# A change to a kernel

A Trainium2 kernel in raw Bass. Each change is traced through the code before it is run; then its result is given, and at the end why.

## The inputs

From the reference program:

~~~python
kernel_name = 'mk_xattn_seq_d4_seqx_r8_5d1ffe'
~~~

The reference program's inputs, by name, type and shape:

~~~text
x: float32 [64, 64, 256]
ctx_2048: float32 [64, 64, 256]
mask_BxS2_bf1: bool [64, 64]
L0_xattn_Wn: float32 [64, 64]
L0_xattn_bn: float32 [64]
L0_xattn_Wm: float32 [64, 64]
L0_xattn_bm: float32 [64]
L0_xattn_Wl: float32 [64, 64]
L0_xattn_bl: float32 [64]
L0_xattn_Wo: float32 [64, 64]
L0_xattn_bo: float32 [64]
L1_xattn_Wq: float32 [256, 256]
L1_xattn_Wk: float32 [256, 256]
L1_xattn_Wv: float32 [256, 256]
L1_xattn_Wo: float32 [256, 256]
L1_xattn_ln_gamma: float32 [256]
L1_xattn_ln_beta: float32 [256]
L1_xattn_gate: float32 [1]
L2_xattn_Wq: float32 [256, 256]
L2_xattn_Wk: float32 [256, 256]
L2_xattn_Wv: float32 [256, 256]
L2_xattn_Wo: float32 [256, 256]
L2_xattn_ln_gamma: float32 [256]
L2_xattn_ln_beta: float32 [256]
L2_xattn_gate: float32 [1]
L3_xattn_w_q: float32 [256, 256]
L3_xattn_w_k: float32 [256, 256]
L3_xattn_w_v: float32 [256, 256]
L3_xattn_w_o: float32 [256, 256]
L3_xattn_alpha: float32 []
~~~

## The kernel

This version passes the check below. Parts that the changes do not touch are left out, as marked.

~~~python
from contextlib import ExitStack
import concourse.bass as bass
from concourse import mybir
F32 = mybir.dt.float32
F32R = mybir.dt.float32r
U8 = mybir.dt.uint8
ALU = mybir.AluOpType
ACT = mybir.ActivationFunctionType
AX_X = mybir.AxisListType.X
P = 128
B, C, D = 64, 64, 256
NH, HD = 16, 16
GB = 8
NG = B // GB
NP = GB // 2
TOK = GB * C
HALF = TOK // 2
NK = D // P
NJ = NH // 2
EPS = 1e-5
VW = HD + 1
V0W = C + 1
NS = 3 + 2 * NK + 3
PE_ORDER = """
# ... lines 25 to 29 left out
ACT_ORDER = """
# ... lines 31 to 34 left out
DVE_ORDER = """
# ... lines 36 to 39 left out
PE_FIRST = """
# ... lines 41 to 44 left out
ACT_FIRST = """
# ... lines 46 to 48 left out
DVE_FIRST = """
# ... lines 50 to 52 left out
AHEAD = ("H", 0), ("H", 1), ("L", 0), ("L", 1), ("Q1", 0)
NEXT = ("xT", "cT", "nT", "Mn", "Mm", "V0", "K1", "ST", "MV")
# ... lines 55 to 58 left out
        first, last = index.split("-") if "-" in index else (index, index)
        attends = name[0] in "SXTA" and name[1:].isdigit()
        if not front and (name in NEXT or attends and name[1:] == "0"):
# ... lines 62 to 72 left out
def front_order():
    return [("P", n, i) for n in ("xT", "cT", "nT", "Mn", "Mm", "V0", "K1") for i in range(2)]
def build(nc, x, ctx_in, mask, w, cst, out):
    PE_STEPS, PE_LAST = steps(PE_ORDER, True), steps(PE_ORDER, False)
    ACT_STEPS, ACT_LAST = steps(ACT_ORDER, True), steps(ACT_ORDER, False)
    DVE_STEPS, DVE_LAST = steps(DVE_ORDER, True), steps(DVE_ORDER, False)
    PE_PROLOGUE, ACT_PROLOGUE, DVE_PROLOGUE = steps(PE_FIRST, True), steps(ACT_FIRST, True), steps(DVE_FIRST, True)
    FRONT = front_order()
    EARLY = FRONT + [("P", "Q1", 0)]
    SPLIT_WEIGHTS = [s for s in ACT_PROLOGUE if s[0] == "P" and s not in EARLY and (s[1][0] == "W" and s[1][1] in "qkv" or s[1] in ("Wo1", "Wo2", "M3", "VW3"))]
    def fills_of(order):
        fills = []
        for step in order:
            kind, l, i = (step + (0,))[:3]
            if kind == "P" or kind == "S" or kind == "A" and (l or i % 2 == 0):
                fills.append(step + (0,))
            elif kind == "T":
                fills += [step + (c,) for c in range(2 if l in (1, 2) else 1)]
        banks = {f: n % 8 for n, f in enumerate(fills)}
        nth = {f: n // 8 + 1 for n, f in enumerate(fills)}
        return banks, nth, [list(banks.values()).count(b) for b in range(8)]
    BANK, NTH, PER = fills_of(PE_STEPS)
    BANK_LAST, NTH_LAST, _ = fills_of(PE_LAST)
    BANK_PRO, NTH_PRO, PRO_FILLS = fills_of(PE_PROLOGUE)
    def slots_of(order):
        units = [s for s in order if s[0] == "T" and (s[1] == 0 and s[2] % 2 == 0 or s[1] in (1, 2))]
        return {(l, i // 2 if l == 0 else i): n % 2 for n, (_, l, i) in enumerate(units)}
    SLOT, SLOT_LAST, SLOT_PRO = slots_of(PE_STEPS), slots_of(PE_LAST), slots_of(PE_PROLOGUE)
    def slot(g, l, u, last):
        return (SLOT_PRO if g is None else SLOT_LAST if last else SLOT)[l, u]
    def rows_of(order):
        return {s[1:]: n % 8 for n, s in enumerate(s for s in order if s[0] == "X" and s[1] < 3)}
    ROW, ROW_LAST, ROW_PRO = rows_of(ACT_STEPS), rows_of(ACT_LAST), rows_of(ACT_PROLOGUE)
    def exp_row(g, l, i, last):
        return (ROW_PRO if g is None else ROW_LAST if last else ROW)[l, i]
    def ahead(g, per):
        return 0 if g is None else per * g + per
    def fill(g, step, last, c=0):
        f = step + (c,)
        if g is None:
            return BANK_PRO[f], NTH_PRO[f]
        banks, nth = (BANK_LAST, NTH_LAST) if last else (BANK, NTH)
        return banks[f], g * PER[banks[f]] + (PRO_FILLS[banks[f]] + nth[f])
    def released(bk, n):
        return n + PER[bk]
    with ExitStack() as stack:
        def sb(name, shape, dt=F32):
            return stack.enter_context(nc.sbuf_tensor(name, shape, dt))
        def pair_of(name, shape):
            return sb(name + "_hi", shape, F32R), sb(name + "_lo", shape, F32R)
        def sem(name):
            return stack.enter_context(nc.semaphore(name))
        def bank(name):
            return stack.enter_context(nc.psum_tensor(name, [P, 512], F32))
# ... lines 127 to 134 left out
        kbd = [sb(f"kbd{l}", [P, NK, GB, 2, C]) for l in (1, 2)]
# ... lines 136 to 184 left out
        v_bias_row = [kv_product[:, 2 * l, 0, :] for l in range(2)]
        w0_raw = scratch[:, 10].rearrange("p (i c) -> p i c", i=4)
        beta_row = scratch[:, 11:13]
        v2 = [sb(f"v2_{l}", [P, GB, NJ, 2, VW]) for l in (1, 2)]
        queries = work[:, 12:14, :]
        negmax = sb("negmax", [P, 2, NJ])
        negmax0 = sb("negmax0", [P, GB, 2])
        shifted = sb("shifted", [P, 2, 512])
        wo3T = shifted[:, :, 0:D]
        probs = work[:, 0:8, :]
        probsT = work[:, 8:12, :]
        recip = sb("recip", [P, 2, NH])
# ... lines 197 to 209 left out
        def half_of(t, h):
            return t[:].rearrange("f k (p q c) -> f q k p c", p=NP, q=2)[:, h]
        def turned_pairs(t, h):
            return t[:].rearrange("f k (i q m) -> f q k i m", i=2, q=2)[:, h]
        def by_double_pairs(o):
            return o[:].rearrange("f (k i m) -> f k i m", k=NK, i=2)
        def pair_at(n):
            return 2 * (n % 2) + n // 2
        def batch_of(i):
            p = pair_at(i // 2)
            return 4 * (p % 2) + 2 * (i % 2) + p // 2
        def following(g):
            return 0 if g is None else g + 1
        def by_pairs(o):
            return o[:].rearrange("f (k p c) -> f k p c", k=NK, p=NP)
# ... lines 225 to 230 left out
        cleared, w0_ready = sem("cleared"), sem("w0_ready")
        mask_ready, mix_col_ready, mask_sum_ready = sem("mask_ready"), sem("mix_col_ready"), sem("mask_sum_ready")
        tanh_ready, bl_ready = sem("tanh_ready"), sem("bl_ready")
        pool_held, sp_held, dve_held, act_held, pe_held = sem("pool_held"), sem("sp_held"), sem("dve_held"), sem("act_held"), sem("pe_held")
        mask_set = sem("mask_set")
# ... lines 236 to 239 left out
        half_ready = sem("half_ready")
        norm_bias_ready, x_normed = sem("norm_bias_ready"), sem("x_normed")
        m_hi, ctx_hi, kv_ready = sem("m_hi"), sem("ctx_hi"), sem("kv_ready")
        own_bias_ready, ident_ready, keys_ready = sem("own_bias_ready"), sem("ident_ready"), sem("keys_ready")
        bias_step, o_product_ready = sem("bias_step"), sem("o_product_ready")
        rowmax0, recip0_ready = sem("rowmax0"), sem("recip0_ready")
        rowmax, exps, recip_ready, scaled, state_hi, state_split = sem("rowmax"), sem("exps"), sem("recip_ready"), sem("scaled"), sem("state_hi"), sem("state_split")
# ... lines 247 to 253 left out
        def w_in(m):
            return m.rearrange("(k p) h -> p k h", p=P)
        @blk.sync
        def _(sp):
            def hold(signal, n):
                sp.wait_ge(signal, n)
                sp.sem_inc(sp_held, 1)
            def load_group(g):
                sp.dma_start(x_raw[:], x_g[g]).then_inc(group_loaded, 16)
                sp.dma_start(c_raw[:], c_g[g]).then_inc(group_loaded, 16)
                sp.dma_start(mrow_u8[:].rearrange("r p k -> r (p k)"),
                             m_g[g].unsqueeze(0).broadcast_to([P, TOK])).then_inc(group_loaded, 16)
            def prefetch(g):
                for f in FRONT[:12]:
                    bk, n = fill(g, f, False)
                    hold(full[bk], n)
                hold(normed, 1 if g is None else g + 2)
                hold(mix_ready, 1 if g is None else g + 2)
                load_group(1 if g is None else g + 2)
            def store(g, last):
                for q in range(2):
                    bk, n = fill(g, ("P", "PV", q), last)
                    hold(freed[bk], released(bk, n))
                    sp.dma_start(y_g[g, q], result[:].rearrange("t (p q) h -> t q p h", q=2)[:, q]).then_inc(stored, 16)
                sp.wait_ge(stored, 32 * g + 32)
                sp.sem_inc(result_free, 1)
# ... lines 280 to 301 left out
        def _(pe):
            def split_product(o, lhs, rhs, first, last):
                (lh, ll), (rh, rl) = lhs, rhs
                pe.matmul(o, lh, rh, start=first, stop=False)
                pe.matmul(o, lh, rl, start=False, stop=False)
                return pe.matmul(o, ll, rh, start=False, stop=last)
            def cut(hl, *index):
                return hl[0][index], hl[1][index]
            ALL = slice(None)
            def features_by_tokens(o, wname, m, operand):
                for k in range(NK):
                    mm_ = split_product(o, cut(wT[wname], ALL, k, slice(P * m, P * m + P)), cut(operand, ALL, k, ALL),
                                        k == 0, k == NK - 1)
                return mm_
            def half_group(o, wname, operand):
                for m in range(NK):
                    mm_ = features_by_tokens(o[:, HALF * m:HALF * m + HALF], wname, m, operand)
                return mm_
            def tokens_by_features(o, operand, wname, p):
                for k in range(NK):
                    mm_ = split_product(o, cut(operand, ALL, k, slice(P * p, P * p + P)), cut(wT[wname], ALL, k, ALL),
                                        k == 0, k == NK - 1)
                return mm_
            def wait_banks(g, last, filling, consumed=(), front=()):
                at = None if g is None else 0
                need = {}
                for f, before in ([(filling, 1)] if filling else []) + [(f, 0) for f in consumed]:
                    bk, n = fill(at, f[:3], last, *f[3:])
                    need[bk] = max(need.get(bk, 0), released(bk, n - before))
                for f in front:
                    bk, n = fill(at, f, False)
                    if g == 0:
                        bk, n = fill(None, f, False)
                        n = released(bk, n)
                    need[bk] = max(need.get(bk, 0), n)
                for bk, n in need.items():
                    pe.wait_ge(freed[bk], n if g is None else g * PER[bk] + n)
            def start_fill(g, step, last, c=0, consumed=(), front=()):
                wait_banks(g, last, step + (c,), consumed, front)
                bk, _ = fill(g, step, last, c)
                return psum[bk], full[bk]
            def fronts(*names):
                return [("P", name, i) for name in names for i in range(2)]
            def front_halves(g, name, banks, signals):
                if name == "xT" and g is not None:
                    pe.wait_ge(group_loaded, g * 48 + 96)
                pe.sem_inc(pe_held, 1)
                for n in range(NK * NP):
                    k, p = n // NP, n % NP
                    for h in range(2):
                        rows = slice(C * h, C * h + C)
                        mm_ = pe.transpose(banks[h][:, C * n:C * n + C], (x_raw if name == "xT" else c_raw)[rows, p, P * k:P * k + P],
                                           ident[rows, rows])
                        if n == NK * NP - 1:
                            mm_.then_inc(signals[h], 1)
# ... lines 357 to 369 left out
            def value_quarters(banks, signals):
                for p in range(NP):
                    for s in range(2):
                        for f in range(2):
                            for h in range(2):
                                rows = slice(C * h, C * h + C)
                                mm_ = pe.matmul(banks[h][C * f:C * f + C, (2 * p + s) * C:(2 * p + s + 1) * C],
                                                c_raw[rows, p, P * s + C * f:P * s + C * f + C], wv0[rows, rows], start=True, stop=True)
                                if p == NP - 1 and s and f:
                                    mm_.then_inc(signals[h], 1)
            def proj_step(g, step, last):
                _, name, i = step
                if name in ("xT", "cT", "nT", "Mn", "Mm", "V0") and i:
                    return
                if name == "PV" and i:
                    return
                used = {"O1": [("P", "AT1", i)], "O2": [("P", "AT2", i)], "PV": [("T", 3, 0), ("T", 3, 1)]}.get(name, [])
                if name in ("AT1", "AT2"):
                    used = [("A", int(name[2]), 2 * i + q) for q in range(2)]
                if g is None and name in ("Mn", "Mm", "V0"):
                    used = [("P", "W0" if name == "V0" else "W0T", 0)]
                if name == "K1":
# ... lines 392 to 395 left out
                if g is None and name in ("xT", "cT", "V0"):
                    pe.wait_ge(group_loaded, 48)
                if g is None and name == "V0":
                    pe.wait_ge(cleared, 3)
                if name in ("xT", "cT"):
                    front_halves(g, name, (o, o2), (signal, signal2))
                    return
# ... lines 403 to 431 left out
                elif name in ("Q1", "Q2"):
                    l = int(name[1])
                    pe.wait_ge(state_split, 4 * (following(g) if name == "Q1" and i == 0 else g) + (2 * l - 1 + i))
                    mm_ = half_group(o, f"q{l}", state_hl)
                elif name in ("AT1", "AT2"):
# ... lines 437 to 510 left out
            def scores_step(g, step, last):
# ... lines 512 to 516 left out
                    used = fronts("Mn", "Mm")
                elif l < 3 and l:
                    if l == 1 and i == 0:
                        front = [("P", "Q1", 0)]
                    else:
                        used = [("P", f"Q{l}", i // 4)]
                    if l == 2 and i == 0:
# ... lines 524 to 536 left out
                                    mm_.then_inc(done, 1)
                    return
                elif l < 3:
                    if l == 1 and i == 0:
                        pe.wait_ge(keys_ready, g + 1)
                    strips = [(o, signal)] + [start_fill(g, ("S", l, i + r), last) for r in range(1, 4)]
                    for n in range(2 * NK):
                        p, k = n // NK, n % NK
# ... lines 545 to 559 left out
                                                start=k == 0, stop=k == NK - 1)
                mm_.then_inc(signal, 1)
            def turn_halves(banks, signals, blocks):
                pe.sem_inc(pe_held, 1)
                for n, src in enumerate(blocks):
                    for h in range(2):
                        rows = slice(C * h, C * h + C)
                        mm_ = pe.transpose(banks[h][:, C * n:C * n + C], src[rows], ident[rows, rows])
                        if n == len(blocks) - 1:
                            mm_.then_inc(signals[h], 1)
            def turn_step(g, step, last):
                _, l, i = step
                if l == 0:
                    if i % 2:
                        return
                    o, signal = start_fill(g, step, last, consumed=[("S", 0, i)])
                    o2, signal2 = start_fill(g, ("T", 0, i + 1), last, consumed=[("S", 0, i + 1)])
                    turn_halves((o, o2), (signal, signal2),
                                [probs[:, exp_row(g, 0, n, last), D * u + P * s:D * u + P * s + P]
                                 for n in (i, i + 1) for s in range(2) for u in range(2)])
                elif l < 3:
                    o, signal = start_fill(g, step, last)
                    o2, signal2 = start_fill(g, step, last, 1)
                    pe.wait_ge(exps, 18 * g + (8 * (l - 1) + 4 * (i // 2) + 4))
                    turn_halves((o, o2), (signal, signal2),
                                [probs[:, exp_row(g, l, 4 * (i // 2) + r, last), D * (i % 2) + P * k:D * (i % 2) + P * k + P]
                                 for k in range(NK) for r in range(4)])
                else:
                    o, signal = start_fill(g, step, last)
                    pe.wait_ge(exps, 18 * g + (17 + i))
                    pe.transpose(o[:, 0:P], probs3[:, 2 * i:2 * i + 2, :].rearrange("t q s -> t (q s)"), ident).then_inc(signal, 1)
            def weighted_step(g, step, last):
                _, l, i = step
                used, front = [("T", l, i, 0), ("T", l, i, 1)] if l else [("T", 0, n, 0) for n in (i, i + 1) if i % 2 == 0], ()
                if l and i % 2 == 0:
                    used.append(("P", f"V{l}", i // 2))
                elif i == 0:
                    used += fronts("V0", "xT")
                at = 2 * slot(g, l, i if l else i // 2, last)
                first = step if l or i % 2 == 0 else ("A", 0, i - 1)
                if first == step:
                    o, signal = start_fill(g, step, last, consumed=used, front=front)
                else:
                    wait_banks(g, last, None, consumed=used)
                    bk, _ = fill(g, first, last)
                    o, signal = psum[bk], full[bk]
                if l == 0:
                    for u in range(2):
                        cols = slice((2 * (i % 2) + u) * V0W, (2 * (i % 2) + u + 1) * V0W)
                        for s in range(2):
                            for q in range(2):
                                t0 = D * (i % 2) + P * s + C * u
                                mm_ = pe.matmul(o[C * q:C * q + C, cols], probsT[:, at + q, t0:t0 + C], v0[:, batch_of(i), s, :],
                                                start=s == 0, stop=s == 1)
                    if i % 2:
                        mm_.then_inc(signal, 1)
                    return
                for j in range(NJ):
                    for c in range(2):
                        mm_ = pe.matmul(o[C * c:C * c + C, 2 * VW * j:2 * VW * (j + 1)], probsT[:, at + c, C * j:C * j + C],
                                        v2[l - 1][:, 2 * i + c, j].rearrange("k q v -> k (q v)"), start=True, stop=True)
                mm_.then_inc(signal, 1)
            def iteration(g, last):
                for step in (PE_LAST if last else PE_STEPS):
                    if step[0] == "P":
                        proj_step(g, step, last)
                    elif step[0] == "S":
                        scores_step(g, step, last)
                    elif step[0] == "T":
                        turn_step(g, step, last)
                    elif step[0] == "A":
                        weighted_step(g, step, last)
# ... lines 632 to 648 left out
        def _(act):
            def filled(g, step, last, c=0):
                bk, n = fill(g, step, last, c)
                act.wait_ge(full[bk], n)
                return psum[bk], freed[bk]
            def proj_step(g, step, last):
                _, name, i = step
                if name == "xT":
                    o, free = filled(g, step, last)
                    act.activation(half_of(xT, i), by_pairs(o), ACT.Copy).then_inc(free, 1)
                elif name in ("cT", "nT"):
                    o, _ = filled(g, step, last)
                    if name == "cT":
                        act.activation(turned_pairs(cT[0], i), by_double_pairs(o), ACT.Copy).then_inc(ctx_hi, 1)
                    else:
                        act.activation(half_of(nT[0], i), by_pairs(o), ACT.Copy).then_inc(ctx_hi, 1)
                elif name in ("Mn", "Mm"):
                    o, free = filled(g, step, last)
                    if g is None:
                        bc, nc_ = fill(None, ("P", "GT", 0), False)
                        act.wait_ge(freed[bc], released(bc, nc_))
                    dst, col = (mn, 0) if name == "Mn" else (mm, 1)
                    act.activation(dst[0][:, 2 * i:2 * i + 2, :], o[:].rearrange("c (q t) -> c q t", q=2), ACT.Identity,
                                   bias=w0_cols[:, col:col + 1]).then_inc(m_hi, 1)
                elif name in ("K1", "K2"):
                    o, free = filled(g, step, last)
                    l = int(name[1])
                    for h in range(2):
                        ins = act.activation(kbd[l - 1][:, i, :, h, :], o[:].rearrange("p (b s) -> p b s", s=C), ACT.Identity,
                                             scale=parity[:, h:h + 1], bias=own_bias[:, l - 1, h, i:i + 1])
                    ins.then_inc(free, 1)
                    if l == 1 and i:
                        bk, n = fill(g, step, last)
                        act.wait_ge(free, released(bk, n))
                        act.sem_inc(keys_ready, 1)
                elif name in ("V1", "V2"):
                    o, free = filled(g, step, last)
                    values = v2[int(name[1]) - 1][:, 4 * i:4 * i + 4].rearrange("k (p c) j q v -> k c q p j v", c=2)
                    for c in range(2):
                        for q in range(2):
                            ins = act.activation(values[C * q:C * q + C, c, q, :, :, 0:HD],
                                                 o[C * c:C * c + C, :].rearrange("k (p j q v) -> k q p j v", p=2, q=2, v=HD)[:, q], ACT.Copy)
                    ins.then_inc(free, 1)
                elif name == "K3":
                    o, free = filled(g, step, last)
                    act.activation(k3T[:, i, :], o[:], ACT.Copy).then_inc(free, 1)
                elif name == "V3":
                    o, free = filled(g, step, last)
                    act.activation(v3[:, i, :, :], o[:].rearrange("s (b h) -> s b h", b=2), ACT.Copy).then_inc(free, 1)
                elif name in ("Q1", "Q2"):
                    o, free = filled(g, step, last)
                    act.activation(queries[:, :, HALF * i:HALF * i + HALF], o[:].rearrange("p (k t) -> p k t", k=NK),
                                   ACT.Copy).then_inc(free, 1)
                elif name in ("AT1", "AT2"):
                    o, _ = filled(g, step, last)
                    act.activation(attnT[0][:].rearrange("f k (p t) -> f p k t", p=2),
                                   o[:].rearrange("f (p k t) -> f p k t", p=2, k=NK), ACT.Copy).then_inc(attn_hi, 1)
                elif name == "XN":
                    o, free = filled(g, step, last)
                    act.activation(result[:, 2 * i:2 * i + 2, :], o[:].rearrange("s (q h) -> s q h", q=2), ACT.Copy).then_inc(free, 1)
            def state_high(g, n, last):
                if n < 2:
                    bk, nth = fill(g, ("A", 0, 4 * n + 2), last)
                    act.wait_ge(freed[bk], released(bk, nth))
                else:
                    bk, nth = fill(g, ("P", "O1", n - 2), last)
                    act.wait_ge(freed[bk], released(bk, nth))
                half = slice(HALF * (n % 2), HALF * (n % 2) + HALF)
                act.activation(state_hl[0][:], (state_in if n < 2 else state)[:, :, half], ACT.Copy).then_inc(state_hi, 1)
            def set_mask(g):
                act.wait_ge(mask_turned, 1)
                act.sem_inc(act_held, 1)
                act.activation(group_mask[:].rearrange("k (p c) -> k p c", c=2), mask_keys[:, bass.ds(NP * g, NP), :], ACT.Copy).then_inc(mask_set, 1)
            def exp_step(g, step, last):
                _, l, i = step
# ... lines 724 to 729 left out
                    ins.then_inc(freed[bk], 1)
                elif l < 3:
                    act.wait_ge(freed[bk], released(bk, n))
                    act.activation(probs[:, exp_row(g, l, i, last), :], shifted[:, i % 2, :], ACT.Exp).then_inc(exps, 1)
                else:
                    act.wait_ge(freed[bk], released(bk, n))
                    act.activation(probs3[:, 2 * i:2 * i + 2, :], shifted[:, i, 0:P].rearrange("t (q k) -> t q k", q=2),
                                   ACT.Exp).then_inc(exps, 1)
            def turn_step(g, step, last):
                _, l, i = step
                for c in range(2 if l in (1, 2) else 1):
                    o, free = filled(g, step, last, c)
                    at = 2 * slot(g, l, i // 2 if l == 0 else i, last) + (i % 2 if l == 0 else c) if l < 3 else None
                    if l in (1, 2):
                        if l == 1 and i == 0 and c == 0:
                            act.wait_ge(mask_set, g + 1)
                        act.activation(probsT[:, at, :], o[:], ACT.Copy, scale=group_mask[:, 2 * i + c:2 * i + c + 1]).then_inc(free, 1)
                    elif l == 0:
                        act.activation(probsT[:, at, :], o[:], ACT.Copy).then_inc(free, 1)
                    else:
                        act.activation(probs3T[:, i, :], o[:, 0:P], ACT.Copy).then_inc(free, 1)
            def weight_step(step):
                name = step[1]
# ... lines 753 to 756 left out
                if name in ("VB1", "VB2"):
                    act.activation(v_bias_row[int(name[2]) - 1], o[:, 0:D], ACT.Copy).then_inc(free, 1)
                elif name == "Wo3T":
                    act.activation(wo3T, v, ACT.Identity, scale=gates[:, 2:3]).then_inc(free, 1)
                elif name == "M3":
                    act.activation(wT["k3"][0][:], v, ACT.Copy, scale=D ** -0.5).then_inc(w_hi, 1)
                elif name == "VW3":
                    act.activation(wT["v3"][0][:], v, ACT.Copy).then_inc(w_hi, 1)
                else:
                    which, l = name[1], int(name[2])
                    if which == "o":
                        act.activation(wT[which + name[2]][0][:], v, ACT.Identity, scale=tgates[:, l - 1:l]).then_inc(w_hi, 1)
                    elif which == "q":
                        act.activation(wT[which + name[2]][0][:], v, ACT.Copy).then_inc(w_hi, 1)
                    else:
                        for k in range(NK):
# ... lines 773 to 775 left out
            def iteration(g, last):
                for step in (ACT_LAST if last else ACT_STEPS):
                    if step[0] == "P":
                        proj_step(g, step, last)
                    elif step[0] == "SC":
                        set_mask(g)
                    elif step[0] == "H":
                        state_high(g, step[1], last)
                    elif step[0] == "X":
                        exp_step(g, step, last)
                    elif step[0] == "T":
                        turn_step(g, step, last)
            def normalise_rows(part):
                act.wait_ge(norm_bias_ready, 1)
                if part:
                    act.wait_ge(mix_ready, 1)
                src, dst = ((x_raw, x_norm), (c_raw, c_norm))[part]
                for n in range(NP):
                    t = NP * part + n
                    ins = act.activation(dst[:, n, :], src[:, n, :], ACT.Identity, scale=rstd[:, t:t + 1], bias=norm_bias[:, t:t + 1])
                ins.then_inc(normed if part else x_normed, 1)
            def row_sum(terms, total, scale=1.0):
                return act.activation(terms, terms, ACT.Identity, scale=scale, accum_out=total)
# ... lines 799 to 844 left out
        def _(dve):
            def filled(g, step, last):
                bk, n = fill(g, step, last)
                dve.wait_ge(full[bk], n)
                return psum[bk], freed[bk], released(bk, n)
            def state_low(g, n):
                half = slice(HALF * (n % 2), HALF * (n % 2) + HALF)
                dve.wait_ge(state_hi, 4 * (following(g) if n < 2 else g) + (n + 1))
                dve.tensor_tensor(state_hl[1][:], (state_in if n < 2 else state)[:, :, half], state_hl[0][:].bitcast(F32),
                                  ALU.subtract).then_inc(state_split, 1)
            def proj_step(g, step, last):
# ... lines 856 to 880 left out
                elif name in ("AT1", "AT2"):
                    o, free, _ = filled(g, step, last)
                    dve.wait_ge(attn_hi, 4 * g + (2 * int(name[2]) - 1 + i))
                    dve.tensor_tensor(attnT[1][:].rearrange("f k (p t) -> f p k t", p=2),
                                      o[:].rearrange("f (p k t) -> f p k t", p=2, k=NK),
# ... lines 886 to 894 left out
                                                   in1=(state_in if l == 1 else state)[:, k, half], op0=ALU.add, op1=ALU.add)
                    ins.then_inc(free, 1)
                elif name == "PV":
                    o, free, _ = filled(g, step, last)
                    for pp in range(2 if i == 0 else 0):
                        bx, nx = fill(g, ("P", "XN", pp), last)
                        dve.wait_ge(freed[bx], released(bx, nx))
                    dve.wait_ge(recip_ready, 10 * g + 10)
                    for pp in range(2):
                        r = result[:, 2 * pp + i, :]
                        ins = dve.scalar_tensor_tensor(out=r, in0=o[:, D * pp:D * pp + D], scalar=recip3[:, pp, i:i + 1], in1=r,
                                                       op0=ALU.mult, op1=ALU.add)
                    ins.then_inc(free, 1)
            def scores_step(g, step, last):
                _, l, i = step
                s, free, _ = filled(g, step, last)
                if l == 0:
                    dve.tensor_reduce(negmax0[:, i, :], s[:].rearrange("t (u k) -> t u k", u=2), AX_X, ALU.max,
                                      negate=True).then_inc(rowmax0, 1)
                elif l < 3:
                    sv = s[:].rearrange("t (j k) -> t j k", k=C)
                    dve.tensor_reduce(negmax[:, i % 2, :], sv, AX_X, ALU.max, negate=True).then_inc(rowmax, 1)
                    if l == 2 or i >= 2:
                        dve.wait_ge(exps, 18 * g + (8 * (l - 1) + i - 1))
                    dve.wait_ge(rowmax, 18 * g + (8 * l - 8 + i + 1))
                    dve.tensor_tensor(shifted[:, i % 2, :].rearrange("t (j k) -> t j k", k=C), sv,
                                      negmax[:, i % 2, :].unsqueeze(2).broadcast_to([P, NJ, C]),
                                      ALU.add).then_inc(free, 1)
                else:
                    sv = s[:, 0:P].rearrange("t (q k) -> t q k", q=2)
                    dve.tensor_reduce(negmax[:, i, 0:2], sv, AX_X, ALU.max, negate=True).then_inc(rowmax, 1)
                    dve.wait_ge(exps, 18 * g + (15 + i))
                    dve.wait_ge(rowmax, 18 * g + (17 + i))
                    dve.tensor_tensor(shifted[:, i, 0:P].rearrange("t (q k) -> t q k", q=2), sv,
                                      negmax[:, i, 0:2].unsqueeze(2).broadcast_to([P, 2, C]), ALU.add).then_inc(free, 1)
            def sums_step(g, i):
                dve.wait_ge(exps, 18 * g + (17 + i))
                dve.reduce_sum(sums3[:, i, :], probs3[:, 2 * i:2 * i + 2, :], AX_X).then_inc(sums_ready, 1)
                dve.wait_ge(sums_ready, 2 * g + (i + 1))
                dve.reciprocal(recip3[:, i, :], sums3[:, i, :]).then_inc(recip_ready, 1)
            def weighted_step(g, step, last):
                _, l, i = step
                if l == 0:
                    if i % 2 == 0:
                        return
                    o, free, _ = filled(g, ("A", 0, i - 1), last)
                    p, at = i // 2, pair_at(i // 2)
                    sums = o[:, 0:4 * V0W].rearrange("t (h u v) -> t h u v", h=2, u=2)
                    rz = recip0[:, p % 2, :].rearrange("t (h u) -> t h u", h=2)
                    dve.reciprocal(rz, sums[:, :, :, C]).then_inc(recip0_ready, 1)
                    dve.wait_ge(recip0_ready, ahead(g, 4) + (p + 1))
                    x_scaled = sums[:, :, :, 0:C]
                    dve.tensor_tensor(x_scaled, x_scaled, rz.unsqueeze(3).broadcast_to([P, 2, 2, C]), ALU.mult).then_inc(scaled, 1)
                    dve.wait_ge(scaled, ahead(g, 4) + (p + 1))
                    into, residual = [t[:].rearrange("f u (n r h c) -> f n h r u c", n=2, r=2, h=2)[:, at % 2, at // 2] for t in (state_in, xT)]
                    dve.tensor_tensor(into, x_scaled, residual, ALU.add).then_inc(free, 1)
                    return
                if l == 1 and i == 0:
                    dve.wait_ge(result_free, g + 1)
                o, free, _ = filled(g, step, last)
                sums = o[:, 0:NH * VW].rearrange("t (n v) -> t n v", n=NH)
                dve.reciprocal(recip[:, i % 2, :], sums[:, :, VW - 1]).then_inc(recip_ready, 1)
                dve.wait_ge(recip_ready, 10 * g + (4 * (l - 1) + i + 1))
                dve.tensor_tensor(attn[:, i], sums[:, :, 0:HD], recip[:, i % 2, :].unsqueeze(2).broadcast_to([P, NH, HD]),
                                  ALU.mult).then_inc(free, 1)
            def stats_step(g, p):
                if p == 0:
                    dve.wait_ge(group_loaded, 48 if g is None else 48 * g + 96)
                for t, src in ((p, x_raw), (NP + p, c_raw)):
                    ins = dve.bn_stats(stats[:, t, :], src[:, p, :])
                ins.then_inc(stats_ready, 1)
            def moments_step(g):
                dve.wait_ge(stats_ready, NP if g is None else NP * g + 2 * NP)
                dve.sem_inc(dve_held, 1)
                for t in range(2 * NP):
                    ins = dve.bn_aggr(mean_var[:, t, :], stats[:, t, :])
                ins.then_inc(mv_ready, 1)
# ... lines 972 to 1014 left out
            def iteration(g, last):
                for step in (DVE_LAST if last else DVE_STEPS):
                    if step[0] == "P":
                        proj_step(g, step, last)
                    elif step[0] == "S":
                        scores_step(g, step, last)
                    elif step[0] == "X" and step[1] == 3:
                        sums_step(g, step[2])
                    elif step[0] == "A":
                        weighted_step(g, step, last)
                    elif step[0] == "L":
                        state_low(g, step[1])
                    elif step[0] == "ST":
                        stats_step(g, step[1])
                    elif step[0] == "MV":
                        moments_step(g)
            def ones_of_values():
                dve.memset(v0[:, :, :, C], 1.0).then_inc(cleared, 1)
                dve.wait_ge(cleared, 2)
                for t in v2:
                    for h in range(2):
                        ins = dve.memset(t[C * h:C * h + C, :, :, h, VW - 1], 1.0)
                ins.then_inc(cleared, 1)
            dve.memset(w0_bd, 0.0).then_inc(w0_ready, 1)
            dve.wait_ge(mask_loaded, 16)
            dve.tensor_copy(mask_f[:], mask_u8[:]).then_inc(mask_ready, 1)
            for t in v2:
                ins = dve.memset(t[:], 0.0)
            ins.then_inc(cleared, 1)
            dve.wait_ge(gates_loaded, 48)
            dve.tensor_copy(scale_row[0:3, :], gate_in[:].broadcast_to([3, P])).then_inc(gates_spread, 1)
            for step in DVE_PROLOGUE:
# ... lines 1047 to 1062 left out
                elif step[0] == "TG":
                    bc, nc_ = fill(None, ("P", "GT", 0), False)
                    dve.wait_ge(freed[bc], released(bc, nc_))
                    dve.tensor_copy(bl_wide, w0_cols[:, 2:3].broadcast_to([P, P])).then_inc(bl_ready, 1)
                elif step[0] == "WB":
# ... lines 1068 to 1082 left out
            def hold(signal, n):
                pool.wait_ge(signal, n)
                pool.sem_inc(pool_held, 1)
            def deviations(nth):
                hold(mv_ready, nth)
                pool.tensor_scalar(var_eps[:], mean_var[:, :, 1], EPS, None, ALU.add).then_inc(ve_ready, 1)
                pool.wait_ge(ve_ready, nth)
                pool.tensor_tensor(rstd[:], var_eps[:], half_neg[:], ALU.pow).then_inc(rstd_ready, 1)
# ... lines 1091 to 1113 left out
            def normalise(g):
                nth = g + 2
                deviations(nth)
                hold(rstd_ready, nth)
                for t in list(range(NP, 2 * NP)) + list(range(NP)):
                    src, dst = (x_raw, x_norm) if t < NP else (c_raw, c_norm)
                    ins = pool.tensor_scalar(dst[:, t % NP, :], src[:, t % NP, :], mean_var[:, t, 0:1], rstd[:, t:t + 1],
                                             ALU.subtract, ALU.mult)
                ins.then_inc(normed, 1)
# ... lines 1123 to 1148 left out
_WEIGHTS = ['L0_xattn_Wn', 'L0_xattn_bn', 'L0_xattn_Wm', 'L0_xattn_bm', 'L0_xattn_Wl', 'L0_xattn_bl', 'L0_xattn_Wo',
# ... lines 1150 to 1153 left out
def kernel(**inputs):
# ... lines 1155 to 1160 left out
    def dram(name, a):
        a = _np.ascontiguousarray(a)
        arrays[f"in_{name}_dram"] = a
        return nc.dram_tensor(f"in_{name}_dram", a.shape, _mybir.dt.from_np(a.dtype), kind="ExternalInput").ap()
# ... lines 1165 to 1168 left out
    rows = _np.arange(P)
# ... lines 1170 to 1173 left out
    y = nc.dram_tensor("out_0_dram", (B, C, D), F32, kind="ExternalOutput").ap()
# ... lines 1175 to 1178 left out
~~~

## The check

Each version is built for the chip and then run in the instruction-level simulator with its race detector on. The run must end, and the outputs must be finite and agree with the reference within bounds. A version can fail by a data race, a semaphore race, a deadlock, NaN or inf, wrong values, a read of memory that it has not written, or a refusal by the build. The simulator fills memory that was never written with NaN and refuses most reads of bytes that still belong to an earlier tile.

## Change 1, to the kernel above

~~~diff
--- before.py
+++ after.py
@@ -185,12 +185,12 @@
         v_bias_row = [kv_product[:, 2 * l, 0, :] for l in range(2)]
         w0_raw = scratch[:, 10].rearrange("p (i c) -> p i c", i=4)
         beta_row = scratch[:, 11:13]
-        v2 = [sb(f"v2_{l}", [P, GB, NJ, 2, VW]) for l in (1, 2)]
+        v2 = [sb(f"v2_{l}", [P, 2, NP, NJ, VW]) for l in (1, 2)]
         queries = work[:, 12:14, :]
         negmax = sb("negmax", [P, 2, NJ])
         negmax0 = sb("negmax0", [P, GB, 2])
-        shifted = sb("shifted", [P, 2, 512])
-        wo3T = shifted[:, :, 0:D]
+        shifted = sb("shifted", [P, 4, 512])
+        wo3T = shifted[:, 0:2, 0:D]
         probs = work[:, 0:8, :]
         probsT = work[:, 8:12, :]
         recip = sb("recip", [P, 2, NH])
@@ -240,7 +240,7 @@
         half_ready = sem("half_ready")
         norm_bias_ready, x_normed = sem("norm_bias_ready"), sem("x_normed")
         m_hi, ctx_hi, kv_ready = sem("m_hi"), sem("ctx_hi"), sem("kv_ready")
-        own_bias_ready, ident_ready, keys_ready = sem("own_bias_ready"), sem("ident_ready"), sem("keys_ready")
+        own_bias_ready, ident_ready = sem("own_bias_ready"), sem("ident_ready")
         bias_step, o_product_ready = sem("bias_step"), sem("o_product_ready")
         rowmax0, recip0_ready = sem("rowmax0"), sem("recip0_ready")
         rowmax, exps, recip_ready, scaled, state_hi, state_split = sem("rowmax"), sem("exps"), sem("recip_ready"), sem("scaled"), sem("state_hi"), sem("state_split")
@@ -325,15 +325,15 @@
             def wait_banks(g, last, filling, consumed=(), front=()):
                 at = None if g is None else 0
                 need = {}
-                for f, before in ([(filling, 1)] if filling else []) + [(f, 0) for f in consumed]:
-                    bk, n = fill(at, f[:3], last, *f[3:])
-                    need[bk] = max(need.get(bk, 0), released(bk, n - before))
                 for f in front:
                     bk, n = fill(at, f, False)
                     if g == 0:
                         bk, n = fill(None, f, False)
                         n = released(bk, n)
                     need[bk] = max(need.get(bk, 0), n)
+                for f, before in [(f, 0) for f in consumed] + ([(filling, 1)] if filling else []):
+                    bk, n = fill(at, f[:3], last, *f[3:])
+                    need[bk] = max(need.get(bk, 0), released(bk, n - before))
                 for bk, n in need.items():
                     pe.wait_ge(freed[bk], n if g is None else g * PER[bk] + n)
             def start_fill(g, step, last, c=0, consumed=(), front=()):
@@ -383,9 +383,9 @@
                     return
                 if name == "PV" and i:
                     return
-                used = {"O1": [("P", "AT1", i)], "O2": [("P", "AT2", i)], "PV": [("T", 3, 0), ("T", 3, 1)]}.get(name, [])
+                used = {"O1": [("P", "AT1", i)], "O2": [("P", "AT2", i)], "PV": [("T", 3, 1), ("T", 3, 0)]}.get(name, [])
                 if name in ("AT1", "AT2"):
-                    used = [("A", int(name[2]), 2 * i + q) for q in range(2)]
+                    used = [("A", int(name[2]), 2 * i + q) for q in (1, 0)]
                 if g is None and name in ("Mn", "Mm", "V0"):
                     used = [("P", "W0" if name == "V0" else "W0T", 0)]
                 if name == "K1":
@@ -396,7 +396,7 @@
                 if g is None and name in ("xT", "cT", "V0"):
                     pe.wait_ge(group_loaded, 48)
                 if g is None and name == "V0":
-                    pe.wait_ge(cleared, 3)
+                    pe.wait_ge(cleared, 2)
                 if name in ("xT", "cT"):
                     front_halves(g, name, (o, o2), (signal, signal2))
                     return
@@ -517,7 +517,7 @@
                     used = fronts("Mn", "Mm")
                 elif l < 3 and l:
                     if l == 1 and i == 0:
-                        front = [("P", "Q1", 0)]
+                        front = [("P", "K1", 1), ("P", "K1", 0), ("P", "Q1", 0)]
                     else:
                         used = [("P", f"Q{l}", i // 4)]
                     if l == 2 and i == 0:
@@ -537,8 +537,6 @@
                                     mm_.then_inc(done, 1)
                     return
                 elif l < 3:
-                    if l == 1 and i == 0:
-                        pe.wait_ge(keys_ready, g + 1)
                     strips = [(o, signal)] + [start_fill(g, ("S", l, i + r), last) for r in range(1, 4)]
                     for n in range(2 * NK):
                         p, k = n // NK, n % NK
@@ -560,7 +558,6 @@
                                                 start=k == 0, stop=k == NK - 1)
                 mm_.then_inc(signal, 1)
             def turn_halves(banks, signals, blocks):
-                pe.sem_inc(pe_held, 1)
                 for n, src in enumerate(blocks):
                     for h in range(2):
                         rows = slice(C * h, C * h + C)
@@ -572,25 +569,25 @@
                 if l == 0:
                     if i % 2:
                         return
+                    o2, signal2 = start_fill(g, ("T", 0, i + 1), last, consumed=[("S", 0, i + 1)])
                     o, signal = start_fill(g, step, last, consumed=[("S", 0, i)])
-                    o2, signal2 = start_fill(g, ("T", 0, i + 1), last, consumed=[("S", 0, i + 1)])
                     turn_halves((o, o2), (signal, signal2),
                                 [probs[:, exp_row(g, 0, n, last), D * u + P * s:D * u + P * s + P]
                                  for n in (i, i + 1) for s in range(2) for u in range(2)])
                 elif l < 3:
+                    pe.wait_ge(exps, 18 * g + (8 * (l - 1) + 4 * (i // 2) + 4))
                     o, signal = start_fill(g, step, last)
                     o2, signal2 = start_fill(g, step, last, 1)
-                    pe.wait_ge(exps, 18 * g + (8 * (l - 1) + 4 * (i // 2) + 4))
                     turn_halves((o, o2), (signal, signal2),
                                 [probs[:, exp_row(g, l, 4 * (i // 2) + r, last), D * (i % 2) + P * k:D * (i % 2) + P * k + P]
                                  for k in range(NK) for r in range(4)])
                 else:
+                    pe.wait_ge(exps, 18 * g + (17 + i))
                     o, signal = start_fill(g, step, last)
-                    pe.wait_ge(exps, 18 * g + (17 + i))
                     pe.transpose(o[:, 0:P], probs3[:, 2 * i:2 * i + 2, :].rearrange("t q s -> t (q s)"), ident).then_inc(signal, 1)
             def weighted_step(g, step, last):
                 _, l, i = step
-                used, front = [("T", l, i, 0), ("T", l, i, 1)] if l else [("T", 0, n, 0) for n in (i, i + 1) if i % 2 == 0], ()
+                used, front = [("T", l, i, 1), ("T", l, i, 0)] if l else [("T", 0, n, 0) for n in (i + 1, i) if i % 2 == 0], ()
                 if l and i % 2 == 0:
                     used.append(("P", f"V{l}", i // 2))
                 elif i == 0:
@@ -615,9 +612,13 @@
                         mm_.then_inc(signal, 1)
                     return
                 for j in range(NJ):
-                    for c in range(2):
-                        mm_ = pe.matmul(o[C * c:C * c + C, 2 * VW * j:2 * VW * (j + 1)], probsT[:, at + c, C * j:C * j + C],
-                                        v2[l - 1][:, 2 * i + c, j].rearrange("k q v -> k (q v)"), start=True, stop=True)
+                    for h in range(2):
+                        rows = slice(C * h, C * h + C)
+                        for c in range(2):
+                            q = h ^ c
+                            n = 2 * j + q
+                            mm_ = pe.matmul(o[C * c:C * c + C, VW * n:VW * n + VW], probsT[rows, at + c, C * j:C * j + C],
+                                            v2[l - 1][rows, q, i, j, :], start=True, stop=True)
                 mm_.then_inc(signal, 1)
             def iteration(g, last):
                 for step in (PE_LAST if last else PE_STEPS):
@@ -673,21 +674,18 @@
                 elif name in ("K1", "K2"):
                     o, free = filled(g, step, last)
                     l = int(name[1])
-                    for h in range(2):
-                        ins = act.activation(kbd[l - 1][:, i, :, h, :], o[:].rearrange("p (b s) -> p b s", s=C), ACT.Identity,
+                    slots = kbd[l - 1][:, i].rearrange("p (n c) q s -> p n (c q) s", c=2)
+                    for h, own in enumerate((slots[:, :, 0::3, :], slots[:, :, 1:3, :])):
+                        ins = act.activation(own, o[:].rearrange("p (n c s) -> p n c s", c=2, s=C), ACT.Identity,
                                              scale=parity[:, h:h + 1], bias=own_bias[:, l - 1, h, i:i + 1])
                     ins.then_inc(free, 1)
-                    if l == 1 and i:
-                        bk, n = fill(g, step, last)
-                        act.wait_ge(free, released(bk, n))
-                        act.sem_inc(keys_ready, 1)
                 elif name in ("V1", "V2"):
                     o, free = filled(g, step, last)
-                    values = v2[int(name[1]) - 1][:, 4 * i:4 * i + 4].rearrange("k (p c) j q v -> k c q p j v", c=2)
-                    for c in range(2):
-                        for q in range(2):
-                            ins = act.activation(values[C * q:C * q + C, c, q, :, :, 0:HD],
-                                                 o[C * c:C * c + C, :].rearrange("k (p j q v) -> k q p j v", p=2, q=2, v=HD)[:, q], ACT.Copy)
+                    values = v2[int(name[1]) - 1][:, :, 2 * i:2 * i + 2, :, 0:HD]
+                    heads = o[:].rearrange("k (p j q v) -> k q p j v", p=2, q=2, v=HD)
+                    act.activation(values[:, 0], heads[:, 0], ACT.Copy)
+                    for h in range(2):
+                        ins = act.activation(values[C * h:C * h + C, 1], heads[C - C * h:2 * C - C * h, 1], ACT.Copy)
                     ins.then_inc(free, 1)
                 elif name == "K3":
                     o, free = filled(g, step, last)
@@ -730,7 +728,7 @@
                     ins.then_inc(freed[bk], 1)
                 elif l < 3:
                     act.wait_ge(freed[bk], released(bk, n))
-                    act.activation(probs[:, exp_row(g, l, i, last), :], shifted[:, i % 2, :], ACT.Exp).then_inc(exps, 1)
+                    act.activation(probs[:, exp_row(g, l, i, last), :], shifted[:, i % 4, :], ACT.Exp).then_inc(exps, 1)
                 else:
                     act.wait_ge(freed[bk], released(bk, n))
                     act.activation(probs3[:, 2 * i:2 * i + 2, :], shifted[:, i, 0:P].rearrange("t (q k) -> t q k", q=2),
@@ -738,11 +736,11 @@
             def turn_step(g, step, last):
                 _, l, i = step
                 for c in range(2 if l in (1, 2) else 1):
+                    if l == 1 and i == 0 and c == 0:
+                        act.wait_ge(mask_set, g + 1)
                     o, free = filled(g, step, last, c)
                     at = 2 * slot(g, l, i // 2 if l == 0 else i, last) + (i % 2 if l == 0 else c) if l < 3 else None
                     if l in (1, 2):
-                        if l == 1 and i == 0 and c == 0:
-                            act.wait_ge(mask_set, g + 1)
                         act.activation(probsT[:, at, :], o[:], ACT.Copy, scale=group_mask[:, 2 * i + c:2 * i + c + 1]).then_inc(free, 1)
                     elif l == 0:
                         act.activation(probsT[:, at, :], o[:], ACT.Copy).then_inc(free, 1)
@@ -895,11 +893,11 @@
                                                    in1=(state_in if l == 1 else state)[:, k, half], op0=ALU.add, op1=ALU.add)
                     ins.then_inc(free, 1)
                 elif name == "PV":
-                    o, free, _ = filled(g, step, last)
                     for pp in range(2 if i == 0 else 0):
                         bx, nx = fill(g, ("P", "XN", pp), last)
                         dve.wait_ge(freed[bx], released(bx, nx))
                     dve.wait_ge(recip_ready, 10 * g + 10)
+                    o, free, _ = filled(g, step, last)
                     for pp in range(2):
                         r = result[:, 2 * pp + i, :]
                         ins = dve.scalar_tensor_tensor(out=r, in0=o[:, D * pp:D * pp + D], scalar=recip3[:, pp, i:i + 1], in1=r,
@@ -914,16 +912,16 @@
                 elif l < 3:
                     sv = s[:].rearrange("t (j k) -> t j k", k=C)
                     dve.tensor_reduce(negmax[:, i % 2, :], sv, AX_X, ALU.max, negate=True).then_inc(rowmax, 1)
-                    if l == 2 or i >= 2:
-                        dve.wait_ge(exps, 18 * g + (8 * (l - 1) + i - 1))
+                    if l == 2 or i >= 4:
+                        dve.wait_ge(exps, 18 * g + (8 * (l - 1) + i - 3))
                     dve.wait_ge(rowmax, 18 * g + (8 * l - 8 + i + 1))
-                    dve.tensor_tensor(shifted[:, i % 2, :].rearrange("t (j k) -> t j k", k=C), sv,
+                    dve.tensor_tensor(shifted[:, i % 4, :].rearrange("t (j k) -> t j k", k=C), sv,
                                       negmax[:, i % 2, :].unsqueeze(2).broadcast_to([P, NJ, C]),
                                       ALU.add).then_inc(free, 1)
                 else:
                     sv = s[:, 0:P].rearrange("t (q k) -> t q k", q=2)
                     dve.tensor_reduce(negmax[:, i, 0:2], sv, AX_X, ALU.max, negate=True).then_inc(rowmax, 1)
-                    dve.wait_ge(exps, 18 * g + (15 + i))
+                    dve.wait_ge(exps, 18 * g + (13 + i))
                     dve.wait_ge(rowmax, 18 * g + (17 + i))
                     dve.tensor_tensor(shifted[:, i, 0:P].rearrange("t (q k) -> t q k", q=2), sv,
                                       negmax[:, i, 0:2].unsqueeze(2).broadcast_to([P, 2, C]), ALU.add).then_inc(free, 1)
@@ -1030,17 +1028,12 @@
                         moments_step(g)
             def ones_of_values():
                 dve.memset(v0[:, :, :, C], 1.0).then_inc(cleared, 1)
-                dve.wait_ge(cleared, 2)
                 for t in v2:
-                    for h in range(2):
-                        ins = dve.memset(t[C * h:C * h + C, :, :, h, VW - 1], 1.0)
+                    ins = dve.memset(t[:, :, :, :, VW - 1], 1.0)
                 ins.then_inc(cleared, 1)
             dve.memset(w0_bd, 0.0).then_inc(w0_ready, 1)
             dve.wait_ge(mask_loaded, 16)
             dve.tensor_copy(mask_f[:], mask_u8[:]).then_inc(mask_ready, 1)
-            for t in v2:
-                ins = dve.memset(t[:], 0.0)
-            ins.then_inc(cleared, 1)
             dve.wait_ge(gates_loaded, 48)
             dve.tensor_copy(scale_row[0:3, :], gate_in[:].broadcast_to([3, P])).then_inc(gates_spread, 1)
             for step in DVE_PROLOGUE:
~~~

### Trace

1. Hunks in order.
 - `v2` becomes `[P, 2, NP, NJ, VW]`. `shifted` goes from two rows to four, with `wo3T` on rows 0:2.
 - `keys_ready` is dropped.
 - `wait_banks` takes `front` before `consumed` and `filling`; several `used` lists are reversed.
 - V0 waits for `cleared` 2 instead of 3.
 - S(1,0) gets `front` K1,1, K1,0 and Q1,0.
 - `turn_halves` loses its `sem_inc(pe_held, 1)`; `turn_step` waits are permuted.
 - The weighted matmuls for l 1 and 2 become four K=64 products per j.
 - ACT writes `kbd` in a permuted slot order and `v2` in a new layout, reads `shifted[:, i % 4]`, and moves `mask_set` earlier.
 - DVE moves the PV fill wait, changes the `exps` thresholds and the `shifted` row, and drops the `v2` zeroing.

2. Space. `v2` falls from 8*8*2*17*4 = 8704 bytes to 2*4*8*17*4 = 4352, twice, so 8704 saved. `shifted` grows by 4096. The net is smaller.

3. Key order. `slots` merges (c q) into 4. `0::3` takes (c,q) = (0,0) and (1,1); `1:3` takes (0,1) and (1,0). Slot q of batch parity c therefore holds head parity q ^ c, and the two writes cover all four slots. Each output view is p, n=4, 2, 64, which matches `o` as `p n c s`. The softmax works per 64-column block, so a swap inside a batch needs only a matching consumer.

4. Does the value side match? With `q = h ^ c`, the product reads `probsT[rows h, at + c]` and `v2[rows h, q, i, j]`, which must hold batch c = h ^ q.
 - q=0: `values[:, 0]` comes from `heads[:, 0]` on the same partitions, so half h holds c = h.
 - q=1: half 0 reads `heads[64:128]` and half 1 reads `heads[0:64]`, so c = 1 - h.
 - Both agree. Columns `VW * n` with n = 2j + q are the head columns of the old layout. Pairs 2i and 2i+1 are written by V step i for i = 0, 1, covering all four pairs. The arithmetic is consistent.

5. Is any `v2` byte read unwritten? Columns 0:16 come from ACT, and column 16 from `dve.memset(t[:, :, :, :, VW - 1], 1.0)` over every partition and q. The zeros fed the K=128 block form and are no longer read. `cleared` now gets two increments, one from the v0 memset and one after the last v2 memset, so `wait_ge(cleared, 2)` waits for both. The initialization is complete.

6. Four `shifted` rows. Row i%4 was last read by exp i-4 of the same l, whose count is 8(l-1)+i-3, exactly the new threshold.
 - l=1, i=4: `exps` 1, exp (1,0).
 - l=2, i=0: 5, exp (1,4), row 0. l=2, i=7: 12, exp (2,3).
 - l=3, i=0: 13, exp (2,4), row 0; i=1: 14, exp (2,5), row 1.
 - l=1, i<4 in a later group: `sums_step` waited 18g+17 and 18g+18 on DVE, covering all exps of the earlier group where those steps precede.
 The `exp_step` front is partly left out, but the printed reader uses `i % 4` for l<3 and `i` for l=3. `negmax` keeps two rows, and both its writer and its reader sit on DVE; each reduce waits `rowmax` before its use. The counts hold.

7. `keys_ready` removed: what orders the K1 writes before S(1,0)? For g=0, `front` yields the prologue fill and `released`. For g=2, n is PRO+nth and the wait is 2*PER + n, which is the release count of group 2's K1 filled in iteration 1. ACT's `ins.then_inc(free, 1)` is on the second activation. The Trainium skill gives ScalarE a strict FIFO queue, and the old wait used the same count. Taking the maximum per bank cannot weaken a wait. This closes.

8. Permuted waits keep the same set: PV, `mask_set`, `exps` and the T fills each still precede the first consumer on their own queue. In `turn_halves` the lost `pe_held` increment follows the waits; the `wait_ge` calls themselves remain, and the two row halves still write `banks[h]`, separate banks. No cycle is added, since no wait names an event later than before.

9. The weighted product. `o, signal = start_fill(...)` gives one bank. Per j the order is:
 - h=0,c=0: rows 0:64 of the array, output partitions 0:64;
 - h=0,c=1: rows 0:64, output 64:128;
 - h=1,c=0: rows 64:128, output 0:64;
 - h=1,c=1: rows 64:128, output 64:128.
 For j=0, i=0 the columns are 0:17, 17:34, 17:34, 0:17; for j=7 they end at 272, inside the 512 of the bank. Operand partitions agree (both `rows`), so operands are legal. `start=True` clears only bits, and nothing accumulates, so values already written stay.

10. Can two row tiles write this bank together? The first and third products use disjoint array rows, so they are different row tiles, and both write quadrants 0 and 1 of the same bank. Only one product separates them, and it too can overlap. The Trainium skill's PSUM page says different row tiles may not access one PSUM bank at the same time, that software must synchronise them, and that the measured result in one bank and quadrant is PSUM_COLLISION. Its TensorE page says products in distinct row groups run concurrently, starting about 4 ns apart. Program order on the queue therefore does not separate them.

11. Is anything else separating them? No wait stands between the h loops; the sole increment is `mm_.then_inc(signal, 1)` after all 32 products. Elsewhere the printed code gives each row half its own bank: `front_halves`, `value_quarters` and `turn_halves` all write `banks[h]`. The former weighted product contracted all 128 rows, so it had one row tile. This one mixes both in one bank for every j, i and l of 1 and 2.

12. Weighing. The layouts, counts and initialization close. What remains is the unsynchronised pair of row tiles in one bank, met at the first A step with l=1 in every group. The values would be right if the writes were serial, so the forecast is a PSUM bank conflict, with some doubt whether the detector flags PE against itself.

Verdict before the run: it fails with a data race (chance of passing: 27 in 100).

### Result

The version failed with a data race.

~~~text
PsumBankConflict: PSUM bank conflict (core 0): PE WRITE(psum2) and the earlier PE WRITE(psum2) both use PSUM bank 2, partitions 0-31, and nothing orders them: the earlier instruction is PE instruction #531 and engine PE is only synchronized with PE instructions through #496. PSUM collision: two Tensor Engine matmuls from different row tiles (stationary operands at SBUF partitions 0 and 64, tiling mode 64x64) write the same PSUM bank quadrant (partitions 0-63 and 0-63) without ordering. The PE array runs different row tiles of one tiling mode concurrently; on trn2 this is NRT error 1004 (PSUM_COLLISION) at 4 or more fp32 columns per matmul and silently wrong sums at 1-2 columns.
Prior Instruction I-887 :  PE Matmult wait:S[freed2]>=22 out=[dt.float32@psum2_set:[[512, 64], [1, 17]]] in=[dt.float32@v2_1_set:[[1088, 64], [1, 17]], dt.float32@work_set+4096:[[7168, 64], [1, 64]]] start_tensor_calc=True stop_tensor_calc=True tile_size=(64, 64) tile_position=(0, 0) 
Current Instruction I-889 :  PE Matmult out=[dt.float32@psum2_set+17:[[512, 64], [1, 17]]] in=[dt.float32@v2_1_set+70176:[[1088, 64], [1, 17]], dt.float32@work_set+462848:[[7168, 64], [1, 64]]] start_tensor_calc=True stop_tensor_calc=True tile_size=(64, 64) tile_position=(64, 0) 
~~~

## Trying a fix

Step 10 found this fault: prior I-887 (partitions 0, columns 0:17) is its product h=0, c=0; current I-889 (partitions 64, from 17) is h=1, c=0, both in `psum2`. A repair must supply completion order between row halves; one semaphore does it without new banks.

~~~diff
--- before.py
+++ after.py
@@ -241,5 +241,5 @@
         norm_bias_ready, x_normed = sem("norm_bias_ready"), sem("x_normed")
         m_hi, ctx_hi, kv_ready = sem("m_hi"), sem("ctx_hi"), sem("kv_ready")
-        own_bias_ready, ident_ready = sem("own_bias_ready"), sem("ident_ready")
+        own_bias_ready, ident_ready, half_summed = sem("own_bias_ready"), sem("ident_ready"), sem("half_summed")
         bias_step, o_product_ready = sem("bias_step"), sem("o_product_ready")
         rowmax0, recip0_ready = sem("rowmax0"), sem("recip0_ready")
@@ -612,7 +612,8 @@
                         mm_.then_inc(signal, 1)
                     return
-                for j in range(NJ):
-                    for h in range(2):
-                        rows = slice(C * h, C * h + C)
+                turns = [s for s in (PE_LAST if last else PE_STEPS) if s[0] == "A" and s[1]]
+                for h in range(2):
+                    rows = slice(C * h, C * h + C)
+                    for j in range(NJ):
                         for c in range(2):
                             q = h ^ c
@@ -620,4 +621,7 @@
                             mm_ = pe.matmul(o[C * c:C * c + C, VW * n:VW * n + VW], probsT[rows, at + c, C * j:C * j + C],
                                             v2[l - 1][rows, q, i, j, :], start=True, stop=True)
+                    if h == 0:
+                        mm_.then_inc(half_summed, 1)
+                        pe.wait_ge(half_summed, len(turns) * g + turns.index(step) + 1)
                 mm_.then_inc(signal, 1)
             def iteration(g, last):
~~~

All 16 products of `h` 0 finish before the first of `h` 1 starts, so one row tile at a time writes the bank; the two column halves use different quadrants. `half_summed` rises once per weighted step, and its count follows the PE order itself. It takes the place freed by `keys_ready`. A wrong count would deadlock, and the run stopped early enough for a later fault of the change to be hidden, but the trace's other counts recompute correctly. Chance of passing: 83 in 100.

The patched version passed the check.

The run confirms that ordering the row halves cures the fault, and that the layout the first failure hid agrees with the reference; the patched version was not run on a chip. What it gives up is overlap of the two row tiles in a step. "rises once per weighted step" is true for l of 1 and 2 only: the l = 0 branch returns earlier. "A wrong count would deadlock" holds only for a count that is too high; one that is too low would let the second half start before the first has finished. Nor is completion order the only repair: a bank for each row half would also do.

## Why change 1 failed

The deciding rule is in both the message and the Trainium skill's PSUM page: different row tiles of one tiling mode must not write one bank and quadrant unordered, even in disjoint columns. Before the change each product contracted all 128 partitions, so the bank had one row tile and queue order was enough. The fault is real on the chip too: both sources give error 1004 at four or more fp32 columns, and these products have 17.

The trace in hindsight. The forecast was right. Steps 9 to 11 decided it and hold. Step 12's doubt is settled: the detector does flag PE against itself. The value-layout agreement of steps 3 and 4 was not reached in the failing run; the patched version keeps that layout and agrees with the reference. The removal of `keys_ready` and the four `shifted` rows also remain in it, so steps 6 and 7 agree with a simulator pass. Step 6 used the DVE step order and part of `exp_step`, which are left out. Two of its sentences are inexact: for `i` below 4 the last reader of the row belongs to an earlier l or group, as its own cases show, and it is the `tensor_tensor`, not the reduce, that waits for `rowmax`.

To carry over. When a full 128-row matmul is split into row halves, check which bank and output quadrants the halves write: different row tiles of one tiling mode that would write one bank and quadrant need separate banks or quadrants, or a wait or an explicit drain between them, even for disjoint columns.
